# A change to a kernel

A Trainium2 kernel in raw Bass. Each change is traced through the code before it is run; then its result is given, and at the end why.

## The inputs

From the reference program:

~~~python
kernel_name = 'mk_conv_seq_d2_conv_nchw128_03a95c'
~~~

The reference program's inputs, by name, type and shape:

~~~text
x: float32 [32, 128, 64, 64]
L0_conv_od_weight: float32 [4, 128, 1, 3, 3]
L0_conv_fc_w: float32 [16, 128]
L0_conv_bn_gamma: float32 [16]
L0_conv_bn_beta: float32 [16]
L0_conv_bn_mean: float32 [16]
L0_conv_bn_var: float32 [16]
L0_conv_ch_w: float32 [128, 16]
L0_conv_ch_b: float32 [128]
L0_conv_sp_w: float32 [9, 16]
L0_conv_sp_b: float32 [9]
L0_conv_ke_w: float32 [4, 16]
L0_conv_ke_b: float32 [4]
L0_conv_b1_w: float32 [128, 128]
L0_conv_b1_b: float32 [128]
L0_conv_b2_w: float32 [128, 128]
L0_conv_b2_b: float32 [128]
L0_conv_ln_w: float32 [128]
L0_conv_ln_b: float32 [128]
L1_conv_W_in: float32 [128, 512]
L1_conv_conv_w: float32 [256, 2]
L1_conv_conv_b: float32 [256]
L1_conv_W_x: float32 [256, 40]
L1_conv_W_dt: float32 [8, 256]
L1_conv_b_dt: float32 [256]
L1_conv_A_log: float32 [256, 16]
L1_conv_D: float32 [256]
L1_conv_W_out: float32 [256, 128]
L1_conv_gn_gamma: float32 [128]
L1_conv_gn_beta: float32 [128]
~~~

## The kernel

This version passes the check below. Parts that the changes do not touch are left out, as marked.

~~~python
from contextlib import ExitStack
import concourse.bass as bass
import concourse.mybir as mybir
import numpy as np
F32 = mybir.dt.float32
BF16 = mybir.dt.bfloat16
ALU = mybir.AluOpType
ACT = mybir.ActivationFunctionType
AX = mybir.AxisListType
LN_EXP = "natural_log_exp_and_others"
P = 128
H = W = 64
L = H * W
T = 512
CH = L // T
ROWS = T // W
DI = 2
NS = 16
DSUB = P // NS
SUB = 2 * P // DSUB
SLOTS = SUB // 2
QUADS = SUB // 4
R = 8
NDBL = R + 2 * NS
KK = 4
AA = 16
TAPS = 9
HQ = 4
RD = 4
RX = 3
BN_EPS, LN_EPS, GN_EPS = 1e-5, 1e-6, 1e-5
GROUPS = 4
NJ = 4
NQ = NS // NJ
DG = 4
DW = P // DG
QUADS = DI * NQ
NT = QUADS * DG
RA = 3
HQ = 4
NB = 2
PE_XH, PE_Z, PE_DBL, PE_DT, PE_OUT = (1, 2), (3, 5), 7, 10, 18
PE_CONV = (8, 9, 11, 12, 13, 14, 15, 16, 17)
PE_Y, PE_GC, PE_VAR = 19, 24, 27
ACT_XZ, ACT_DBL, ACT_SP, ACT_DT, ACT_OUT = 5, 9, (12, 13, 14), 17, 23
ACT_CONV, ACT_GELU, ACT_SQ, ACT_RSTD = 18, 21, 26, 29
DVE_NORM, DVE_Y1, DVE_DT, DVE_Y0, DVE_GATE = 0, 8, 16, 24, 23
GN_STATS, GN_SUM, GN_MOM, GN_RSTD, GN_SCALE, GN_SILU = 24, 25, 25, 27, 28, 29
GN_ADD = {29: (0, 1, 2), 30: (3, 4, 5), 31: (6, 7)}
def subgroup(i):
    u = i // 2
    return u // 8, 2 * (u % 2) + i % 2, (u % 8) // 2
HURRIED = (15, 31)
BANK = [0, 1, 2]
for tile in range(3, NT):
    BANK.append(BANK[tile - (2 if tile in HURRIED else 4 if tile - 1 in HURRIED else 3)])
AGE = [2 if tile in HURRIED else 4 if (tile - 1) % NT in HURRIED else 3 for tile in range(NT)]
assert all(BANK[tile] == BANK[tile - AGE[tile]] for tile in range(NT))
BY_DVE = (0, 2, 3, 4, 6)
ND, SHARED, SPLIT = len(BY_DVE), 3, 2
PE_SHARED, DVE_SHARED = 6, 8
POOL_CHUNKS, POOL_SLOTS, ATT_CHUNK = (1, 2, 3, 4), (10, 11), CH - 3
ATT_FC, ATT_H, ATT_MM, ATT_SUM, ATT_EXP, ATT_WTS = 24, 25, 26, 28, 29, 31
def slot(q):
    return 1 + q // 2 % 2 if q % 2 else 0
def build_program(nc, a, out):
    B = a["x"].shape[0]
    x_d = a["x"].rearrange("b c h w -> b c (h w)")
    o_d = out.rearrange("b c h w -> b c (h w)")
    dt_d = nc.dram_tensor("dt_d", [2, DI, P, T], F32, kind="Internal").ap()
    dtx_d = nc.dram_tensor("dtx_d", [2, DI, P, T], F32, kind="Internal").ap()
    bc_d = nc.dram_tensor("bc_d", [2, 2 * NS, T], F32, kind="Internal").ap()
    ctx = ExitStack()
    with ctx:
        def sb(name, shape, dt=F32):
            return ctx.enter_context(nc.sbuf_tensor(name, shape, dt))
        def sem(name):
            return ctx.enter_context(nc.semaphore(name))
# ... lines 79 to 86 left out
        dsum = sb("dsum", [P, DW])
        bsel = sb("bsel", [NDBL + 1, NQ, P])
        part = sb("part", [P, CH])
        bn_s = sb("bn_s", [AA, 4])
        nch_b = sb("nch_b", [P, 1])
        h_att = sb("h_att", [AA, CH + 1])
        hrep = sb("hrep", [AA, P])
        att = sb("att", [P, 40])
        wts = sb("wts", [P, TAPS])
        diag = sb("diag", [P, TAPS, P])
        eps = sb("eps", [P, 3])
        x1 = sb("x1", [P, 1 + L])
        x1n = sb("x1n", [P, 1 + 2 * T])
        o = sb("o", [P, L])
        osum = sb("osum", [P, 2, CH])
        gst = sb("gst", [P, 2])
        gmv = sb("gmv", [P, 6])
        xin = sb("xin", [P, 2, (ROWS + 2) * W])
        gbuf = sb("gbuf", [P, T])
        sq = sb("sq", [P, T])
        ysb = sq
        xh = sb("xh", [P, 2, DI, T])
        sz = sb("sz", [P, 2, DI, T])
        dbl = sb("dbl", [64, 2, T])
        dt = sb("dt", [P, DI, T])
        sp = sb("sp", [P, DI, T])
        dtx = sp
        dt_rep = sb("dt_rep", [P, DI, DG, T])
        dtx_rep = sb("dtx_rep", [P, DI, DG, T])
        b_rep = sb("b_rep", [P, 2, NB, T])
        c_rep = sb("c_rep", [P, 2, NQ, T])
        dbx = sb("dbx", [P, 3, DG, T])
        hq = sb("hq", [P, HQ, DG, T])
        carry = sb("carry", [P, QUADS, DG])
        y = sb("y", [P, DI, T])
        spare = {"cw_rows": hq[:, 0, 0, :].rearrange("p (k m) -> p k m", k=2), "W_in": hq[:, 0, 1, :]}
        w.update(spare)
        ps_a = ctx.enter_context(nc.psum_tensor("ps_a", [P, RA, T], F32))
        ps_b = ctx.enter_context(nc.psum_tensor("ps_b", [P, T], F32))
        ps_acc = ctx.enter_context(nc.psum_tensor("ps_acc", [P, T], F32))
        pp = ctx.enter_context(nc.psum_tensor("pp", [P, 3, T], F32))
        def x1_cols(c, shift=0):
            c = c % CH
            return (x1n if c < 2 else x1)[:, 1 - shift + c * T:1 - shift + (c + 1) * T]
# ... lines 131 to 141 left out
             "z_mm z_done exp_done bsel_mm bmul_dve bmul_pool scan_done cmul_done carry_done "
             "sum_done yz_done out_mm o_done gst_done gmm_done gmv_done grs_done gsc_done silu_done "
             "fin_done stored lnv_done t_done t2_done dt_out dtx_out bc_out").split()]
        x_loaded = [x_loaded_even, sem("x_loaded_odd")]
        wait_taken, kept, att_step, a_loaded = sem("wait_taken"), sem("kept"), sem("att_step"), sem("a_loaded")
        first_done = sem("first_done")
        dt_repd = [sem("dt_repd_0"), sem("dt_repd_1")]
        dtx_repd = [sem("dtx_repd_0"), sem("dtx_repd_1")]
        bc_repd = [sem("bc_repd_even"), sem("bc_repd_odd")]
        n_weights = len(names) + 1
        block = ctx.enter_context(nc.Block())
        mm = nc.tensor.matmul
        @block.sync
        def _(sp_e):
            for k in range(CH):
                sp_e.dma_start(o[:, k * T:(k + 1) * T], x_d[0, :, k * T:(k + 1) * T]).then_inc(image_in, 16)
            for n in names:
                sp_e.dma_start(w[n][:], a[n]).then_inc(w_loaded, 16)
            sp_e.dma_start(Wz[:], a["W_in"][:, 2 * P:4 * P]).then_inc(w_loaded, 16)
            def load_pool(b, c):
                sp_e.wait_ge(x1_done, b * CH + c + 2)
                sp_e.sem_inc(wait_taken, 1)
                for k, dst in enumerate((gbuf, sq)):
                    col = (2 * POOL_CHUNKS.index(c) + k) * T
                    sp_e.dma_start(dst[:], x_d[bass.ds(b + 1, 1), :, col:col + T].rearrange("o c l -> (o c) l")
                                   ).then_inc(pool_in, 16)
            def load_x(b, c):
                if not (isinstance(b, int) and b * CH + c < 2):
                    sp_e.wait_ge(x1_done, b * CH + c - 1)
                    sp_e.sem_inc(wait_taken, 1)
                r0, r1 = max(ROWS * (c % CH) - 1, 0), min(ROWS * (c % CH + 1) + 1, H)
                d0 = r0 - (ROWS * (c % CH) - 1)
                sp_e.dma_start(xin[:, c % 2, d0 * W:(d0 + r1 - r0) * W],
                               x_d[bass.ds(b + c // CH, 1), :, r0 * W:r1 * W].rearrange("o c l -> (o c) l")
                               ).then_inc(x_loaded[c % 2], 16)
            def spread_bc(b, c):
                first = isinstance(b, int) and b * CH + c < 2
                sp_e.wait_ge(dbl_done, b * CH + c + 1)
                sp_e.sem_inc(wait_taken, 1)
                sp_e.dma_start(bc_d[c % 2], dbl[R:NDBL, c % 2, :]).then_inc(bc_out, 16)
                if not first:
                    sp_e.wait_ge(cmul_done, (b * CH + c - 1) * QUADS)
                    sp_e.sem_inc(wait_taken, 1)
                sp_e.wait_ge(bc_out, 16 * (b * CH + c + 1))
                sp_e.sem_inc(wait_taken, 1)
                rows = bc_d[c % 2].rearrange("(k m j) t -> k j m t", k=2, m=NQ)
                for j in range(NJ):
                    sp_e.dma_start(b_rep[DW * j:DW * j + DW, c % 2, :, :],
                                   rows[0, j, 1::2, :].unsqueeze(0).to_broadcast([DW, NB, T])).then_inc(bc_repd[c % 2], 16)
                for j in range(NJ):
                    sp_e.dma_start(c_rep[DW * j:DW * j + DW, c % 2, :, :],
                                   rows[1, j].unsqueeze(0).to_broadcast([DW, NQ, T])).then_inc(bc_repd[c % 2], 16)
            def spread_dt(b, c, d):
                if d == 0:
                    sp_e.wait_ge(dt_done, b * CH + c + 1)
                    sp_e.sem_inc(wait_taken, 1)
                    sp_e.dma_start(dt_d[c % 2].rearrange("d p t -> p d t"), dt[:]).then_inc(dt_out, 16)
                    sp_e.wait_ge(dt_out, 16 * (b * CH + c + 1))
                    sp_e.sem_inc(wait_taken, 1)
                if not (isinstance(b, int) and b * CH + c == 0):
                    sp_e.wait_ge(exp_done, (b * CH + c - 1) * NT + DG * NQ * (d + 1))
                    sp_e.sem_inc(wait_taken, 1)
                src = dt_d[c % 2, d].rearrange("(g w) t -> w g t", g=DG)
                for j in range(NJ):
                    sp_e.dma_start(dt_rep[DW * j:DW * j + DW, d, :, :], src).then_inc(dt_repd[d], 16)
            def spread_dtx(b, c, d):
                if d == 0:
                    sp_e.wait_ge(dtx_done, b * CH + c + 1)
                    sp_e.sem_inc(wait_taken, 1)
                    sp_e.dma_start(dtx_d[c % 2].rearrange("d p t -> p d t"), dtx[:]).then_inc(dtx_out, 16)
                    sp_e.wait_ge(dtx_out, 16 * (b * CH + c + 1))
                    sp_e.sem_inc(wait_taken, 1)
                if not (isinstance(b, int) and b * CH + c == 0):
                    sp_e.wait_ge(bmul_dve, (b * CH + c - 1) * ND + sum(q // NQ <= d for q in BY_DVE))
                    sp_e.sem_inc(wait_taken, 1)
                    sp_e.wait_ge(bmul_pool, (b * CH + c - 1) * (QUADS // 2) + 2 * (d + 1))
                    sp_e.sem_inc(wait_taken, 1)
                src = dtx_d[c % 2, d].rearrange("(g w) t -> w g t", g=DG)
                for j in range(NJ):
                    sp_e.dma_start(dtx_rep[DW * j:DW * j + DW, d, :, :], src).then_inc(dtx_repd[d], 16)
            def store(b):
                for k in range(4):
                    sp_e.wait_ge(fin_done, b * CH + 2 * (k + 1))
                    sp_e.sem_inc(wait_taken, 1)
                    sp_e.dma_start(o_d[bass.ds(b, 1), :, k * (L // 4):(k + 1) * (L // 4)].rearrange("o c l -> (o c) l"),
                                   o[:, k * (L // 4):(k + 1) * (L // 4)]).then_inc(stored, 16)
            def chunk(b, c, end):
                if c + 2 < end:
                    load_x(b, c + 2)
                if c in POOL_CHUNKS and end > CH:
                    load_pool(b, c)
                if c + 1 < end:
                    spread_bc(b, c + 1)
                    spread_dtx(b, c + 1, 0)
                    spread_dt(b, c + 1, 0)
                    spread_dtx(b, c + 1, 1)
                    spread_dt(b, c + 1, 1)
                if c == CH:
                    store(b)
            load_x(0, 0)
            load_x(0, 1)
            spread_bc(0, 0)
            for d in range(DI):
                spread_dtx(0, 0, d)
                spread_dt(0, 0, d)
            chunk(0, 0, CH + 3)
            with sp_e.Fori(0, B - 1, 1) as b:
                for c in range(1, CH + 1):
                    chunk(b, c, CH + 3)
# ... lines 251 to 255 left out
        def _(pe):
            pe.wait_ge(w_loaded, 16 * n_weights)
            def att_hidden(b):
                pe.wait_ge(pool_done, CH * (b + 1))
                mm(pp[0:AA, 1, 0:CH], w["fc_wT"][:], part[:], start=True, stop=True).then_inc(att_pe, 1)
            def att_heads(b):
                pe.wait_ge(att_act, 3 * b + 2)
                mm(pp[:, 1, 16:18], w["ch_wT"][:], hrep[:, 0:2], start=True, stop=True, skip_group_check=True)
                mm(pp[:, 1, 32:45], hrep[:], w["spke_wT"][:], start=True, stop=True,
                   skip_group_check=True).then_inc(att_pe, 1)
            def conv(b, c, t0, t1):
                taps = [4, 0, 1, 2, 3, 5, 6, 7, 8]
                rows = xin[:, c % 2, :].rearrange("p (r w) -> p r w", w=W)
                acc = pp[:, 2, :].rearrange("p (r w) -> p r w", w=W)
                for n in range(t0, t1):
                    kh, kw = divmod(taps[n], 3)
                    ra, rb = (1 if c % CH == 0 and kh == 0 else 0), (ROWS - 1 if c % CH == CH - 1 and kh == 2 else ROWS)
                    ca, cb = (1 if kw == 0 else 0), (W - 1 if kw == 2 else W)
                    last = mm(acc[:, ra:rb, ca:cb], diag[:, taps[n], :], rows[:, ra + kh:rb + kh, ca + kw - 1:cb + kw - 1],
                              start=(n == 0), stop=(n == TAPS - 1))
                if t1 == TAPS:
                    last.then_inc(conv_done, 1)
            def step_conv(b, c, t0, t1):
                if t0 == 0:
                    pe.wait_ge(x_loaded[c % 2], 16 * (b * (CH // 2) + c // 2 + 1))
                    if c % CH == 0:
                        pe.wait_ge(diag_ready, b + c // CH + 1)
                    if not (isinstance(b, int) and b * CH + c < 2):
                        pe.wait_ge(z_done, 2 * (b * CH + c - 1))
                conv(b, c, t0, t1)
            def step_y(b, c):
                pe.wait_ge(y_evac, b * CH + c + 1)
                if not (isinstance(b, int) and b * CH + c == 0):
                    pe.wait_ge(dt_done, b * CH + c)
                mm(pp[:, 2, :], w["b1T"][:], ysb[:], start=True, stop=True)
                mm(pp[:, 0, :], w["b2T"][:], ysb[:], start=True, stop=True).then_inc(y12_done, 1)
            def step_gc(b, c):
                pe.wait_ge(g_done, b * CH + c + 1)
                mm(pp[:, 2, :], w["center"][:], gbuf[:], start=True, stop=True).then_inc(gc_done, 1)
            def step_var(b, c):
                pe.wait_ge(sq_done, b * CH + c + 1)
                mm(pp[:, 0, :], w["ones"][:], sq[:], start=True, stop=True).then_inc(var_done, 1)
            def step_xh(b, c, d):
                if d == 0:
                    pe.wait_ge(x1_done, b * CH + c + 1)
                    if c == 2:
                        pe.wait_ge(kept, b + 1)
                elif not (isinstance(b, int) and b * CH + c < 3):
                    pe.wait_ge(o_done, b * CH + c - 2)
                mm(pp[:, d, :], W_taps[:, 1, d * P:(d + 1) * P], x1_cols(c), start=True, stop=False)
                mm(pp[:, d, :], W_taps[:, 0, d * P:(d + 1) * P], x1_cols(c, shift=1), start=False,
                   stop=True).then_inc(xh_mm, 1)
            def step_dbl(b, c):
                pe.wait_ge(xh_done, 2 * (b * CH + c + 1))
                if not (isinstance(b, int) and b * CH + c == 0):
                    pe.wait_ge(z_done, 2 * (b * CH + c))
                for d in range(DI):
                    last = mm(pp[0:NDBL, 0, :], w["Wx"][:, d, :], xh[:, c % 2, d, :], start=(d == 0), stop=(d == 1))
                last.then_inc(dbl_mm, 1)
            def step_dt(b, c):
                pe.wait_ge(dbl_done, b * CH + c + 1)
                for d in range(DI):
                    last = mm(pp[:, d, :], w["wdt"][:, d * P:(d + 1) * P], dbl[0:NDBL + 1, c % 2, :], start=True, stop=True)
                last.then_inc(dt_mm, 1)
            def step_z(b, c, d, alone=False):
                if d == 0:
                    pe.wait_ge(x1_done, b * CH + c + 1 + (0 if alone else 1))
                elif not alone:
                    pe.wait_ge(xh_done, 2 * (b * CH + c + 1) + 1)
                mm(pp[:, 2 - 2 * d, :], Wz[:, d * P:(d + 1) * P], x1_cols(c), start=True, stop=True).then_inc(z_mm, 1)
# ... lines 326 to 334 left out
            def group_sums(b):
                pe.wait_ge(gst_done, b + 1)
                mm(pp[:, 1, 0:2], w["gblock"][:], gst[:], start=True, stop=True).then_inc(gmm_done, 1)
            def select_b(b, c, q):
                n = (b * CH + c) * ND + BY_DVE.index(q)
                pe.wait_ge(dbl_done, b * CH + c + 1)
                if not (isinstance(n, int) and n == 0):
                    pe.wait_ge(bmul_dve, n)
                mm(ps_b[:], bsel[:, q % NQ, :], dbl[0:NDBL + 1, c % 2, :], start=True, stop=True).then_inc(bsel_mm, 1)
# ... lines 344 to 356 left out
            def chunk(b, c, end):
                for u in range(NT):
                    s, g = divmod(u, DG)
                    if g == 0 and s % 2 == 0:
                        if s + 2 < QUADS:
                            select_b(b, c, s + 2)
                        elif c + 1 < end:
                            select_b(b, c + 1, 0)
                    if u == PE_SHARED:
                        select_b(b, c, SHARED)
                    if c + 1 < end:
                        for d in range(DI):
                            if u == PE_XH[d]:
                                step_xh(b, c + 1, d)
                    for d in range(DI):
                        if u == PE_Z[d]:
                            step_z(b, c, d, alone=c + 1 >= end)
                    if g == 2:
                        if s >= 2:
                            sum_states(b, c, s - 2)
                        elif c:
                            sum_states(b, c - 1, s + QUADS - 2)
                    if c and u == PE_OUT:
                        step_out(b, c - 1, alone=c + 1 >= end)
                    if c + 1 < end:
                        if u == PE_DBL:
                            step_dbl(b, c + 1)
                        if u == PE_DT:
                            step_dt(b, c + 1)
                    if c + 2 < end:
                        for k in range(TAPS):
                            if u == PE_CONV[k]:
                                step_conv(b, c + 2, k, k + 1)
                        if u == PE_Y:
                            step_y(b, c + 2)
                        if u == PE_GC:
                            step_gc(b, c + 2)
                        if u == PE_VAR:
                            step_var(b, c + 2)
                    if c == CH and u == GN_SUM:
                        group_sums(b)
                    if c == ATT_CHUNK and end > CH:
                        if u == ATT_FC:
                            pe.wait_ge(o_done, b * CH + c)
                            att_hidden(b + 1)
                        if u == ATT_MM:
                            att_heads(b + 1)
            att_hidden(0)
            att_heads(0)
            step_conv(0, 0, 0, TAPS)
            step_y(0, 0)
            step_gc(0, 0)
            step_var(0, 0)
            step_xh(0, 0, 0)
            step_xh(0, 0, 1)
            step_dbl(0, 0)
            step_dt(0, 0)
            step_conv(0, 1, 0, TAPS)
            step_y(0, 1)
            step_gc(0, 1)
            step_var(0, 1)
            select_b(0, 0, 0)
            chunk(0, 0, CH + 3)
            with pe.Fori(0, B - 1, 1) as b:
# ... lines 421 to 430 left out
        def _(act):
            A = nc.scalar.activation
# ... lines 433 to 443 left out
            def pool_part(src, k):
                A(src, src, ACT.Identity, scale=1.0 / L, accum_out=part[:, k:k + 1]).then_inc(pool_done, 1)
            def att_relu(b):
                act.wait_ge(att_pe, 2 * b + 1)
                A(h_att[:, 0:CH], pp[0:AA, 1, 0:CH], ACT.Identity, accum_out=h_att[:, CH:CH + 1]).then_inc(att_act, 1)
                act.wait_ge(att_act, 3 * b + 1)
                A(hrep[:], h_att[:, CH:CH + 1].to_broadcast([AA, P]), ACT.Relu, scale=bn_s[:, 2:3],
                  bias=bn_s[:, 3:4]).then_inc(att_act, 1)
            def att_exp(b):
                act.wait_ge(att_dve, 3 * b + 3)
                A(ke, s13[:, 9:13], ACT.Exp, bias=kmx, accum_out=ksum)
                A(pp[:, 1, 48:57], s13[:, 0:9], ACT.Exp, scale=-1.0)
                A(ech, pp[:, 1, 16:17], ACT.Exp, scale=-1.0, bias=nch_b[:]).then_inc(att_act, 1)
            def evac_conv(b, c):
                act.wait_ge(conv_done, b * CH + c + 1)
                A(ysb[:], pp[:, 2, :], ACT.Copy).then_inc(y_evac, 1)
            def gelu(b, c):
                act.wait_ge(y12_done, b * CH + c + 1)
                A(gbuf[:], pp[:, 2, :], ACT.Gelu, bias=w["vec0"][:, 0:1]).then_inc(gelu_done, 1)
            def square(b, c):
                act.wait_ge(gc_done, b * CH + c + 1)
                if not (isinstance(b, int) and b * CH + c < 3):
                    act.wait_ge(o_done, b * CH + c - 2)
                A(sq[:], pp[:, 2, :], ACT.Square).then_inc(sq_done, 1)
            def rstd(b, c):
                act.wait_ge(var_done, b * CH + c + 1)
                A(sq[:], pp[:, 0, :], ACT.Ln, bias=eps[:, 1:2]).then_inc(lnv_done, 1)
                act.wait_ge(lnv_done, b * CH + c + 1)
                A(sq[:], sq[:], ACT.Exp, scale=-0.5).then_inc(rstd_done, 1)
            def silu_xh(b, c, d):
                act.wait_ge(xh_mm, 2 * (b * CH + c) + d + 1)
                A(xh[:, c % 2, d, :], pp[:, d, :], ACT.Silu, bias=w["cb"][:, d:d + 1]).then_inc(xh_done, 1)
# ... lines 476 to 493 left out
            def silu_z(b, c, d):
                act.wait_ge(z_mm, 2 * (b * CH + c) + d + 1)
                A(sz[:, c % 2, d, :], pp[:, 2 - 2 * d, :], ACT.Silu).then_inc(z_done, 1)
            def evac_out(b, c):
                act.wait_ge(out_mm, b * CH + c + 1)
                if c == 0:
                    act.wait_ge(stored, 64 * b + 16)
                A(o[:, c * T:(c + 1) * T], pp[:, 1, :], ACT.Identity, accum_out=osum[:, 0, c:c + 1])
                A(sq[:], pp[:, 1, :], ACT.Square, accum_out=osum[:, 1, c:c + 1]).then_inc(o_done, 1)
# ... lines 503 to 511 left out
            def add_carry(b, c, i):
                q, g = divmod(i, DG)
                m = (b * CH + c) * QUADS + q
                if g == 0:
                    if q % 2:
                        act.wait_ge(bmul_pool, (b * CH + c) * (QUADS // 2) + q // 2 + 1)
                    if q in BY_DVE:
                        act.wait_ge(bmul_dve, (b * CH + c) * ND + BY_DVE.index(q) + 1)
                    act.wait_ge(carry_done, m - QUADS + 1)
                act.wait_ge(exp_done, (b * CH + c) * NT + i + 1)
                first = dbx[:, slot(q), g, 0:1]
                A(first, ps_a[:, BANK[i], 0:1], ACT.Identity, scale=carry[:, q, g:g + 1], bias=first).then_inc(first_done, 1)
            def keep_carry(b, c, q):
                n = (b * CH + c) * QUADS + q
                act.wait_ge(scan_done, DG * (n + 1))
                A(carry[:, q, :].unsqueeze(2), hq[:, q % HQ, :, T - 1:T], ACT.Copy).then_inc(carry_done, 1)
            def group_rstd(b):
                act.wait_ge(gmv_done, 3 * b + 3)
                A(gmv[:, 2:3], gmv[:, 2:3], ACT.Ln, bias=eps[:, 2:3]).then_inc(grs_done, 1)
                act.wait_ge(grs_done, 2 * b + 1)
                A(gmv[:, 3:4], gmv[:, 2:3], ACT.Exp, scale=-0.5).then_inc(grs_done, 1)
            def group_silu(b):
                act.wait_ge(gsc_done, 2 * b + 2)
# ... lines 535 to 539 left out
                act.preload_act_table_set(LN_EXP)
            def evac_dt(b, c):
                act.wait_ge(dtx_done, b * CH + c + 1)
                if not (isinstance(b, int) and b * CH + c == 0):
                    act.wait_ge(dt_out, 16 * (b * CH + c))
                A(dt[:], pp[:, 0:2, :], ACT.Copy).then_inc(dt_done, 1)
            def make_diag(b):
                act.wait_ge(att_done, b + 1)
                for k in range(TAPS):
                    last = A(diag[:, k, :], w["ident"][:], ACT.Identity, scale=wts[:, k:k + 1])
                last.then_inc(diag_ready, 1)
            def keep_first(b):
                act.wait_ge(x1_done, b * CH + 2)
                A(x1[:, 1:1 + 2 * T], x1n[:, 1:1 + 2 * T], ACT.Copy).then_inc(kept, 1)
            def chunk(b, c, end):
                for u in range(NT):
                    s, g = divmod(u, DG)
                    if g == 0:
# ... lines 558 to 571 left out
                    elif c + 1 < end:
                        decay(b, c + 1, u + RA - NT)
                    if c and u == ACT_OUT:
                        evac_out(b, c - 1)
                    if c == 1 and u == 0:
                        keep_first(b)
                    if c in POOL_CHUNKS and end > CH and u in POOL_SLOTS:
                        k = POOL_SLOTS.index(u)
                        if k == 0:
                            act.wait_ge(pool_in, 32 * (b * len(POOL_CHUNKS) + c))
                        pool_part((gbuf, sq)[k][:], 2 * POOL_CHUNKS.index(c) + k)
                    if c == ATT_CHUNK and end > CH:
                        if u == ATT_H:
                            att_relu(b + 1)
                        if u == ATT_EXP:
                            att_exp(b + 1)
                    if c == CH - 2 and u == 0 and c + 2 < end:
                        act.wait_ge(conv_done, b * CH + CH)
                        make_diag(b + 1)
                    if u == ACT_XZ:
                        if c + 1 < end:
                            silu_xh(b, c + 1, 0)
                            silu_xh(b, c + 1, 1)
                        if c % CH:
                            add_carry(b, c, u + 3)
# ... lines 597 to 620 left out
            for k in range(CH):
                pool_part(o[:, k * T:(k + 1) * T], k)
            act.wait_ge(batch_done, 1)
            act.preload_act_table_set(LN_EXP)
            att_relu(0)
            att_exp(0)
            make_diag(0)
            evac_conv(0, 0)
            gelu(0, 0)
            act.preload_act_table_set(LN_EXP)
            square(0, 0)
            rstd(0, 0)
            silu_xh(0, 0, 0)
# ... lines 634 to 643 left out
            rstd(0, 1)
            act.wait_ge(a_loaded, 16 * DI * NJ * 4)
            A(A_neg[:], A_neg[:], ACT.Exp).then_inc(setup_act, 1)
            act.wait_ge(setup_act, 3)
            A(A_neg[:], A_neg[:], ACT.Copy, scale=-1.0).then_inc(setup_act, 1)
            act.wait_ge(setup_act, 4)
            for i in range(RA):
# ... lines 651 to 662 left out
        def _(dve):
            v = nc.vector
            for k, e in enumerate((BN_EPS, LN_EPS, GN_EPS)):
                v.memset(eps[:, k:k + 1], e).then_inc(consts_ready, 1)
            v.memset(dbl[:], 1.0).then_inc(consts_ready, 1)
            v.memset(x1n[:, 0:1], 0.0).then_inc(stored, 16)
            dve.wait_ge(w_loaded, 16 * n_weights)
            v.tensor_reduce(dsum[:].unsqueeze(2), w["ident"][:].rearrange("p (k m) -> p m k", k=NJ), AX.X, ALU.add)
            for m in range(NQ):
                v.tensor_copy(bsel[:, m, :].rearrange("r (j w) -> r j w", j=NJ),
                              w["ident"][0:NDBL + 1, R + NJ * m:R + NJ * m + NJ].unsqueeze(2).to_broadcast([NDBL + 1, NJ, DW]))
            for d in range(DI):
                v.tensor_scalar(D_diag[:, d, :], w["ident"][:], w["Dv"][:, d:d + 1], None, ALU.mult)
            dve.wait_ge(setup_act, 2)
            v.tensor_tensor(bn_s[:, 2:3], bn_s[:, 1:2], w["bn"][:, 0:1], ALU.mult).then_inc(t_done, 1)
# ... lines 678 to 686 left out
            def att_sums(b):
                dve.wait_ge(att_pe, 2 * b + 2)
                v.tensor_tensor(s13, pp[:, 1, 32:45], w["spke_b"][:], ALU.add).then_inc(att_dve, 1)
                dve.wait_ge(att_dve, 3 * b + 1)
                v.tensor_reduce(kmx, s13[:, 9:13], AX.X, ALU.max).then_inc(att_dve, 1)
                dve.wait_ge(att_dve, 3 * b + 2)
                v.tensor_scalar(kmx, kmx, -1.0, None, ALU.mult).then_inc(att_dve, 1)
            def att_weights(b):
                acc = pp[:, 1, 64:64 + TAPS]
                dve.wait_ge(att_act, 3 * b + 3)
                v.tensor_scalar(chs, ech, 1.0, ksum, ALU.add, ALU.mult).then_inc(att_step, 1)
                dve.wait_ge(att_step, 7 * b + 1)
                v.tensor_scalar(den9, pp[:, 1, 48:57], 1.0, chs, ALU.add, ALU.mult).then_inc(att_step, 1)
                v.tensor_scalar(acc, w["od"][:, 0, :], ke[:, 0:1], None, ALU.mult).then_inc(att_step, 1)
                dve.wait_ge(att_step, 7 * b + 2)
                v.reciprocal(den9, den9).then_inc(att_step, 1)
                for k in range(1, KK):
                    dve.wait_ge(att_step, 7 * b + 3 + k)
                    v.scalar_tensor_tensor(acc, w["od"][:, k, :], ke[:, k:k + 1], acc, ALU.mult, ALU.add).then_inc(att_step, 1)
                dve.wait_ge(att_step, 7 * b + 7)
                v.tensor_tensor(wts[:], acc, den9, ALU.mult).then_inc(att_done, 1)
            def gate(b, c):
                dve.wait_ge(gelu_done, b * CH + c + 1)
                v.scalar_tensor_tensor(gbuf[:], pp[:, 0, :], w["vec0"][:, 1:2], gbuf[:], ALU.add, ALU.mult).then_inc(g_done, 1)
            def norm(b, c):
                dve.wait_ge(rstd_done, b * CH + c + 1)
                v.scalar_tensor_tensor(pp[:, 2, :], pp[:, 2, :], w["vec0"][:, 2:3], sq[:], ALU.mult, ALU.mult).then_inc(t2_done, 1)
            def add_input(b, c):
                dve.wait_ge(t2_done, b * CH + c + 1)
                v.scalar_tensor_tensor(x1_cols(c), pp[:, 2, :], w["vec0"][:, 3:4],
                                       xin[:, c % 2, W:W + T], ALU.add, ALU.add).then_inc(x1_done, 1)
            def softplus(b, c):
                dve.wait_ge(sp_done, 3 * (b * CH + c + 1))
                v.scalar_tensor_tensor(pp[:, 0:2, :], pp[:, 0:2, :], 0.0, sp[:], ALU.max, ALU.add).then_inc(step_done, 1)
            def dt_x(b, c):
                dve.wait_ge(step_done, b * CH + c + 1)
                v.tensor_tensor(dtx[:], pp[:, 0:2, :], xh[:, c % 2, :, :], ALU.mult).then_inc(dtx_done, 1)
            def y_gate(b, c, d):
                dve.wait_ge(sum_done, (b * CH + c) * QUADS + NQ * (d + 1))
                dve.wait_ge(z_done, 2 * (b * CH + c) + d + 1)
                if d == 0 and not (isinstance(b, int) and b * CH + c == 0):
                    dve.wait_ge(out_mm, b * CH + c)
                v.tensor_tensor(y[:, d, :], ps_acc[:], sz[:, c % 2, d, :], ALU.mult).then_inc(yz_done, 1)
            def weigh_inputs(b, c, q):
                d = q // NQ
                dve.wait_ge(bsel_mm, (b * CH + c) * ND + BY_DVE.index(q) + 1)
                if q % NQ == 0:
                    dve.wait_ge(dtx_repd[d], 16 * NJ * (b * CH + c + 1))
                n = (b * CH + c) * QUADS + q
                if not (isinstance(n, int) and n < 4):
                    dve.wait_ge(scan_done, DG * (n - (3 if q == SHARED else 1)))
                elif n == 2:
                    dve.wait_ge(scan_done, DG)
                m = SPLIT if q == SHARED else DG
                v.tensor_tensor(dbx[:, slot(q), 0:m, :], dtx_rep[:, d, 0:m, :],
                                ps_b[:].unsqueeze(1).to_broadcast([P, m, T]), ALU.mult).then_inc(bmul_dve, 1)
            def scan(b, c, i):
                q, g = divmod(i, DG)
# ... lines 745 to 758 left out
            def group_stats(b):
                dve.wait_ge(o_done, b * CH + CH)
                v.tensor_reduce(gst[:].unsqueeze(2), osum[:], AX.X, ALU.add).then_inc(gst_done, 1)
# ... lines 762 to 769 left out
            def group_scale(b):
                dve.wait_ge(grs_done, 2 * b + 2)
                v.tensor_scalar(gmv[:, 4:5], gmv[:, 3:4], w["gn"][:, 0:1], None, ALU.mult).then_inc(gsc_done, 1)
                dve.wait_ge(gsc_done, 2 * b + 1)
                v.tensor_scalar(gmv[:, 5:6], gmv[:, 0:1], gmv[:, 4:5], w["gn"][:, 1:2], ALU.mult, ALU.add).then_inc(gsc_done, 1)
            def add_residual(b, k):
                s = slice(k * T, (k + 1) * T)
                dve.wait_ge(silu_done, CH * b + k + 1)
                v.tensor_tensor(o[:, s], pp[:, k % 2, :], x1[:, 1 + s.start:1 + s.stop], ALU.add).then_inc(fin_done, 1)
            def chunk(b, c, end):
                for u in range(NT):
                    s, g = divmod(u, DG)
                    scan(b, c, u)
                    if g == 1 and s % 2:
                        if s + 1 < QUADS:
                            weigh_inputs(b, c, s + 1)
                        elif c + 1 < end:
                            weigh_inputs(b, c + 1, 0)
                    if c and u == DVE_Y1:
                        y_gate(b, c - 1, 1)
                    if u == DVE_SHARED:
                        weigh_inputs(b, c, SHARED)
                    if u == DVE_Y0:
                        y_gate(b, c, 0)
                    if c + 1 < end:
                        if u == DVE_NORM:
                            norm(b, c + 1)
                            add_input(b, c + 1)
                        if u == DVE_DT:
                            softplus(b, c + 1)
                            dt_x(b, c + 1)
                    if c + 2 < end:
                        if u == DVE_GATE:
                            gate(b, c + 2)
                    if c == ATT_CHUNK and end > CH:
                        if u == ATT_SUM:
                            att_sums(b + 1)
                        if u == ATT_WTS:
                            att_weights(b + 1)
                    if c == CH:
                        if u == GN_STATS:
                            group_stats(b)
                        if u == GN_MOM:
                            group_moments(b)
                        if u == GN_SCALE:
                            group_scale(b)
                        for k in GN_ADD.get(u, ()):
                            add_residual(b, k)
# ... lines 818 to 838 left out
        @block.gpsimd
        def _(pool):
            g = nc.gpsimd
            def weigh_inputs(b, c, q):
                n = (b * CH + c) * QUADS + q
                d = q // NQ
                if q == 1:
                    pool.wait_ge(bc_repd[c % 2], 16 * 2 * NJ * (b * (CH // 2) + c // 2 + 1))
                if q % NQ == 1:
                    pool.wait_ge(dtx_repd[d], 16 * NJ * (b * CH + c + 1))
                if not (isinstance(n, int) and n < 4):
                    pool.wait_ge(scan_done, DG * (n - 3))
                m = SPLIT if q == SHARED else 0
                g.tensor_tensor(dbx[:, slot(q), m:, :], dtx_rep[:, d, m:, :],
                                b_rep[:, c % 2, q % NQ // 2, :].unsqueeze(1).to_broadcast([P, DG - m, T]),
                                ALU.mult).then_inc(bmul_pool, 1)
            def weigh_states(b, c, q):
                n = (b * CH + c) * QUADS + q
                quad = hq[:, q % HQ, :, :]
                pool.wait_ge(carry_done, n + 1)
                g.tensor_tensor(quad, quad, c_rep[:, c % 2, q % NQ, :].unsqueeze(1).to_broadcast([P, DG, T]),
                                ALU.mult).then_inc(cmul_done, 1)
            def chunk(b, c, end):
                for s in range(QUADS):
                    if s % 2 == 0:
                        weigh_inputs(b, c, s + 1)
                    if s:
                        weigh_states(b, c, s - 1)
                    elif c:
                        weigh_states(b, c - 1, QUADS - 1)
            pool.wait_ge(batch_done, 1)
            chunk(0, 0, CH + 3)
            with pool.Fori(0, B - 1, 1) as b:
                for c in range(1, CH + 1):
                    chunk(b, c, CH + 3)
            for c in range(1, CH):
                chunk(B - 1, c, CH)
# ... lines 876 to 920 left out
def kernel(**inputs):
# ... lines 922 to 925 left out
    args = {n: nc.dram_tensor(f"in_{n}", v.shape, mybir.dt.from_np(v.dtype), kind="ExternalInput").ap()
            for n, v in arrays.items()}
    out = nc.dram_tensor("out", arrays["x"].shape, F32, kind="ExternalOutput").ap()
# ... lines 929 to 932 left out
~~~

## The check

Each version is built for the chip and then run in the instruction-level simulator with its race detector on. The run must end, and the outputs must be finite and agree with the reference within bounds. A version can fail by a data race, a semaphore race, a deadlock, NaN or inf, wrong values, a read of memory that it has not written, or a refusal by the build. The simulator fills memory that was never written with NaN and refuses most reads of bytes that still belong to an earlier tile.

## Change 1, to the kernel above

~~~diff
--- before.py
+++ after.py
@@ -40,7 +40,7 @@
 HQ = 4
 NB = 2
 PE_XH, PE_Z, PE_DBL, PE_DT, PE_OUT = (1, 2), (3, 5), 7, 10, 18
-PE_CONV = (8, 9, 11, 12, 13, 14, 15, 16, 17)
+PE_CONV = (11, 12, 13)
 PE_Y, PE_GC, PE_VAR = 19, 24, 27
 ACT_XZ, ACT_DBL, ACT_SP, ACT_DT, ACT_OUT = 5, 9, (12, 13, 14), 17, 23
 ACT_CONV, ACT_GELU, ACT_SQ, ACT_RSTD = 18, 21, 26, 29
@@ -59,7 +59,8 @@
 BY_DVE = (0, 2, 3, 4, 6)
 ND, SHARED, SPLIT = len(BY_DVE), 3, 2
 PE_SHARED, DVE_SHARED = 6, 8
-POOL_CHUNKS, POOL_SLOTS, ATT_CHUNK = (1, 2, 3, 4), (10, 11), CH - 3
+POOL_CHUNKS, POOL_SLOTS, ATT_CHUNK = (1, 2, 3, 4), (10, 11), CH - 4
+TAP_SPREAD, TAP_MM, TAP_KEEP, TAP_DIAG = 24, 26, 28, (30, 31)
 ATT_FC, ATT_H, ATT_MM, ATT_SUM, ATT_EXP, ATT_WTS = 24, 25, 26, 28, 29, 31
 def slot(q):
     return 1 + q // 2 % 2 if q % 2 else 0
@@ -93,7 +94,10 @@
         hrep = sb("hrep", [AA, P])
         att = sb("att", [P, 40])
         wts = sb("wts", [P, TAPS])
-        diag = sb("diag", [P, TAPS, P])
+        gmask = sb("gmask", [P, GROUPS])
+        wspread = sb("wspread", [P, GROUPS, TAPS])
+        wsel = sb("wsel", [96, GROUPS, 3])
+        diag = sb("diag", [96, 3, GROUPS, DW])
         eps = sb("eps", [P, 3])
         x1 = sb("x1", [P, 1 + L])
         x1n = sb("x1n", [P, 1 + 2 * T])
@@ -101,7 +105,8 @@
         osum = sb("osum", [P, 2, CH])
         gst = sb("gst", [P, 2])
         gmv = sb("gmv", [P, 6])
-        xin = sb("xin", [P, 2, (ROWS + 2) * W])
+        xin = sb("xin", [P, 2, T])
+        xr = sb("xr", [96, GROUPS, T])
         gbuf = sb("gbuf", [P, T])
         sq = sb("sq", [P, T])
         ysb = sq
@@ -113,7 +118,7 @@
         dtx = sp
         dt_rep = sb("dt_rep", [P, DI, DG, T])
         dtx_rep = sb("dtx_rep", [P, DI, DG, T])
-        b_rep = sb("b_rep", [P, 2, NB, T])
+        b_rep = sb("b_rep", [P, NB, T])
         c_rep = sb("c_rep", [P, 2, NQ, T])
         dbx = sb("dbx", [P, 3, DG, T])
         hq = sb("hq", [P, HQ, DG, T])
@@ -145,6 +150,8 @@
         x_loaded = [x_loaded_even, sem("x_loaded_odd")]
         wait_taken, kept, att_step, a_loaded = sem("wait_taken"), sem("kept"), sem("att_step"), sem("a_loaded")
         first_done = sem("first_done")
+        xr_loaded, rows_zero = sem("xr_loaded"), sem("rows_zero")
+        b_repd = [sem("b_repd_1"), sem("b_repd_3")]
         dt_repd = [sem("dt_repd_0"), sem("dt_repd_1")]
         dtx_repd = [sem("dtx_repd_0"), sem("dtx_repd_1")]
         bc_repd = [sem("bc_repd_even"), sem("bc_repd_odd")]
@@ -169,11 +176,21 @@
                 if not (isinstance(b, int) and b * CH + c < 2):
                     sp_e.wait_ge(x1_done, b * CH + c - 1)
                     sp_e.sem_inc(wait_taken, 1)
-                r0, r1 = max(ROWS * (c % CH) - 1, 0), min(ROWS * (c % CH + 1) + 1, H)
-                d0 = r0 - (ROWS * (c % CH) - 1)
-                sp_e.dma_start(xin[:, c % 2, d0 * W:(d0 + r1 - r0) * W],
-                               x_d[bass.ds(b + c // CH, 1), :, r0 * W:r1 * W].rearrange("o c l -> (o c) l")
+                img = x_d[bass.ds(b + c // CH, 1), :, :]
+                r0 = ROWS * (c % CH)
+                sp_e.dma_start(xin[:, c % 2, :], img[:, :, r0 * W:(r0 + ROWS) * W].rearrange("o c l -> (o c) l")
                                ).then_inc(x_loaded[c % 2], 16)
+            def load_shifted(b, c):
+                if not (isinstance(b, int) and b * CH + c == 0):
+                    sp_e.wait_ge(conv_done, b * CH + c)
+                    sp_e.sem_inc(wait_taken, 1)
+                img = x_d[bass.ds(b + c // CH, 1), :, :]
+                r0 = ROWS * (c % CH) - 1
+                for j in range(3):
+                    ra, rb = max(r0 + j, 0), min(r0 + j + ROWS, H)
+                    sp_e.dma_start(xr[DW * j:DW * j + DW, :, (ra - r0 - j) * W:(rb - r0 - j) * W],
+                                   img[:, :, ra * W:rb * W].rearrange("o (g c) l -> (o c) g l", g=GROUPS)
+                                   ).then_inc(xr_loaded, 16)
             def spread_bc(b, c):
                 first = isinstance(b, int) and b * CH + c < 2
                 sp_e.wait_ge(dbl_done, b * CH + c + 1)
@@ -186,11 +203,16 @@
                 sp_e.sem_inc(wait_taken, 1)
                 rows = bc_d[c % 2].rearrange("(k m j) t -> k j m t", k=2, m=NQ)
                 for j in range(NJ):
-                    sp_e.dma_start(b_rep[DW * j:DW * j + DW, c % 2, :, :],
-                                   rows[0, j, 1::2, :].unsqueeze(0).to_broadcast([DW, NB, T])).then_inc(bc_repd[c % 2], 16)
-                for j in range(NJ):
                     sp_e.dma_start(c_rep[DW * j:DW * j + DW, c % 2, :, :],
                                    rows[1, j].unsqueeze(0).to_broadcast([DW, NQ, T])).then_inc(bc_repd[c % 2], 16)
+            def spread_b(b, c, k):
+                if not (isinstance(b, int) and b * CH + c == 0):
+                    sp_e.wait_ge(bmul_pool, (b * CH + c - 1) * (QUADS // 2) + 3 + k)
+                    sp_e.sem_inc(wait_taken, 1)
+                rows = bc_d[c % 2].rearrange("(k m j) t -> k j m t", k=2, m=NQ)
+                for j in range(NJ):
+                    sp_e.dma_start(b_rep[DW * j:DW * j + DW, k, :],
+                                   rows[0, j, 2 * k + 1, :].unsqueeze(0).to_broadcast([DW, T])).then_inc(b_repd[k], 16)
             def spread_dt(b, c, d):
                 if d == 0:
                     sp_e.wait_ge(dt_done, b * CH + c + 1)
@@ -228,19 +250,26 @@
             def chunk(b, c, end):
                 if c + 2 < end:
                     load_x(b, c + 2)
+                    load_shifted(b, c + 2)
                 if c in POOL_CHUNKS and end > CH:
                     load_pool(b, c)
                 if c + 1 < end:
                     spread_bc(b, c + 1)
                     spread_dtx(b, c + 1, 0)
                     spread_dt(b, c + 1, 0)
+                    spread_b(b, c + 1, 0)
                     spread_dtx(b, c + 1, 1)
+                    spread_b(b, c + 1, 1)
                     spread_dt(b, c + 1, 1)
                 if c == CH:
                     store(b)
             load_x(0, 0)
+            load_shifted(0, 0)
             load_x(0, 1)
+            load_shifted(0, 1)
             spread_bc(0, 0)
+            spread_b(0, 0, 0)
+            spread_b(0, 0, 1)
             for d in range(DI):
                 spread_dtx(0, 0, d)
                 spread_dt(0, 0, d)
@@ -263,26 +292,29 @@
                 mm(pp[:, 1, 16:18], w["ch_wT"][:], hrep[:, 0:2], start=True, stop=True, skip_group_check=True)
                 mm(pp[:, 1, 32:45], hrep[:], w["spke_wT"][:], start=True, stop=True,
                    skip_group_check=True).then_inc(att_pe, 1)
-            def conv(b, c, t0, t1):
-                taps = [4, 0, 1, 2, 3, 5, 6, 7, 8]
-                rows = xin[:, c % 2, :].rearrange("p (r w) -> p r w", w=W)
-                acc = pp[:, 2, :].rearrange("p (r w) -> p r w", w=W)
-                for n in range(t0, t1):
-                    kh, kw = divmod(taps[n], 3)
-                    ra, rb = (1 if c % CH == 0 and kh == 0 else 0), (ROWS - 1 if c % CH == CH - 1 and kh == 2 else ROWS)
-                    ca, cb = (1 if kw == 0 else 0), (W - 1 if kw == 2 else W)
-                    last = mm(acc[:, ra:rb, ca:cb], diag[:, taps[n], :], rows[:, ra + kh:rb + kh, ca + kw - 1:cb + kw - 1],
-                              start=(n == 0), stop=(n == TAPS - 1))
-                if t1 == TAPS:
-                    last.then_inc(conv_done, 1)
-            def step_conv(b, c, t0, t1):
-                if t0 == 0:
-                    pe.wait_ge(x_loaded[c % 2], 16 * (b * (CH // 2) + c // 2 + 1))
+            def spread_taps(b):
+                pe.wait_ge(diag_ready, 4 * b + 1)
+                for j in range(3):
+                    last = mm(pp[DW * j:DW * j + DW, 1, 64:64 + 3 * GROUPS], dsum[:], wspread[:, :, 3 * j:3 * j + 3],
+                              start=True, stop=True, skip_group_check=True)
+                last.then_inc(diag_ready, 1)
+            def step_conv(b, c, kw):
+                if kw == 1:
+                    pe.wait_ge(xr_loaded, 48 * (b * CH + c + 1))
+                    if c % CH == 0 or c % CH == CH - 1:
+                        pe.wait_ge(rows_zero, 2 * b + 2 * (c // CH) + 1 + (1 if c % CH else 0))
                     if c % CH == 0:
-                        pe.wait_ge(diag_ready, b + c // CH + 1)
+                        pe.wait_ge(diag_ready, 4 * (b + c // CH + 1))
                     if not (isinstance(b, int) and b * CH + c < 2):
                         pe.wait_ge(z_done, 2 * (b * CH + c - 1))
-                conv(b, c, t0, t1)
+                ca, cb = (1 if kw == 0 else 0), (W - 1 if kw == 2 else W)
+                for g in range(GROUPS):
+                    acc = pp[DW * g:DW * g + DW, 2, :].rearrange("p (r w) -> p r w", w=W)
+                    rows = xr[:, g, :].rearrange("p (r w) -> p r w", w=W)
+                    last = mm(acc[:, :, ca:cb], diag[:, kw, g, :], rows[:, :, ca + kw - 1:cb + kw - 1],
+                              start=(kw == 1), stop=(kw == 2), skip_group_check=True)
+                if kw == 2:
+                    last.then_inc(conv_done, 1)
             def step_y(b, c):
                 pe.wait_ge(y_evac, b * CH + c + 1)
                 if not (isinstance(b, int) and b * CH + c == 0):
@@ -384,9 +416,9 @@
                         if u == PE_DT:
                             step_dt(b, c + 1)
                     if c + 2 < end:
-                        for k in range(TAPS):
+                        for k in range(3):
                             if u == PE_CONV[k]:
-                                step_conv(b, c + 2, k, k + 1)
+                                step_conv(b, c + 2, (1, 0, 2)[k])
                         if u == PE_Y:
                             step_y(b, c + 2)
                         if u == PE_GC:
@@ -401,9 +433,13 @@
                             att_hidden(b + 1)
                         if u == ATT_MM:
                             att_heads(b + 1)
+                    if c == ATT_CHUNK + 1 and end > CH and u == TAP_MM:
+                        spread_taps(b + 1)
             att_hidden(0)
             att_heads(0)
-            step_conv(0, 0, 0, TAPS)
+            spread_taps(0)
+            for kw in (1, 0, 2):
+                step_conv(0, 0, kw)
             step_y(0, 0)
             step_gc(0, 0)
             step_var(0, 0)
@@ -411,7 +447,8 @@
             step_xh(0, 0, 1)
             step_dbl(0, 0)
             step_dt(0, 0)
-            step_conv(0, 1, 0, TAPS)
+            for kw in (1, 0, 2):
+                step_conv(0, 1, kw)
             step_y(0, 1)
             step_gc(0, 1)
             step_var(0, 1)
@@ -543,11 +580,30 @@
                 if not (isinstance(b, int) and b * CH + c == 0):
                     act.wait_ge(dt_out, 16 * (b * CH + c))
                 A(dt[:], pp[:, 0:2, :], ACT.Copy).then_inc(dt_done, 1)
-            def make_diag(b):
+            def mask_taps(b):
                 act.wait_ge(att_done, b + 1)
-                for k in range(TAPS):
-                    last = A(diag[:, k, :], w["ident"][:], ACT.Identity, scale=wts[:, k:k + 1])
+                for g in range(GROUPS):
+                    last = A(wspread[:, g, :], wts[:], ACT.Identity, scale=gmask[:, g:g + 1])
                 last.then_inc(diag_ready, 1)
+            def keep_taps(b):
+                act.wait_ge(diag_ready, 4 * b + 2)
+                A(wsel[:].rearrange("p g k -> p (g k)"), pp[0:96, 1, 64:64 + 3 * GROUPS], ACT.Copy).then_inc(diag_ready, 1)
+            def zero_rows(b, c):
+                if not (isinstance(b, int) and b * CH + c == 0):
+                    act.wait_ge(conv_done, b * CH + c)
+                j, row = (0, 0) if c % CH == 0 else (2, ROWS - 1)
+                half = slice(DW * j, DW * j + DW)
+                A(xr[half, :, row * W:row * W + W], w["ident"][half, 0:W].unsqueeze(1).to_broadcast([DW, GROUPS, W]),
+                  ACT.Copy, scale=0.0).then_inc(rows_zero, 1)
+            def make_diag(b, k):
+                act.wait_ge(diag_ready, 4 * b + 3)
+                if not isinstance(b, int):
+                    act.wait_ge(conv_done, b * CH)
+                for kw in ((0, 1), (2,))[k]:
+                    for g in range(GROUPS):
+                        last = A(diag[:, kw, g, :], dsum[0:96, :], ACT.Identity, scale=wsel[:, g, kw:kw + 1])
+                if k:
+                    last.then_inc(diag_ready, 1)
             def keep_first(b):
                 act.wait_ge(x1_done, b * CH + 2)
                 A(x1[:, 1:1 + 2 * T], x1n[:, 1:1 + 2 * T], ACT.Copy).then_inc(kept, 1)
@@ -575,6 +631,8 @@
                         evac_out(b, c - 1)
                     if c == 1 and u == 0:
                         keep_first(b)
+                    if u == 0 and c + 2 < end and (c + 2) % CH in (0, CH - 1):
+                        zero_rows(b, c + 2)
                     if c in POOL_CHUNKS and end > CH and u in POOL_SLOTS:
                         k = POOL_SLOTS.index(u)
                         if k == 0:
@@ -585,9 +643,13 @@
                             att_relu(b + 1)
                         if u == ATT_EXP:
                             att_exp(b + 1)
-                    if c == CH - 2 and u == 0 and c + 2 < end:
-                        act.wait_ge(conv_done, b * CH + CH)
-                        make_diag(b + 1)
+                    if c == ATT_CHUNK + 1 and end > CH:
+                        if u == TAP_SPREAD:
+                            mask_taps(b + 1)
+                        if u == TAP_KEEP:
+                            keep_taps(b + 1)
+                        if u in TAP_DIAG:
+                            make_diag(b + 1, TAP_DIAG.index(u))
                     if u == ACT_XZ:
                         if c + 1 < end:
                             silu_xh(b, c + 1, 0)
@@ -624,7 +686,11 @@
             act.preload_act_table_set(LN_EXP)
             att_relu(0)
             att_exp(0)
-            make_diag(0)
+            zero_rows(0, 0)
+            mask_taps(0)
+            keep_taps(0)
+            make_diag(0, 0)
+            make_diag(0, 1)
             evac_conv(0, 0)
             gelu(0, 0)
             act.preload_act_table_set(LN_EXP)
@@ -668,6 +734,7 @@
             v.memset(x1n[:, 0:1], 0.0).then_inc(stored, 16)
             dve.wait_ge(w_loaded, 16 * n_weights)
             v.tensor_reduce(dsum[:].unsqueeze(2), w["ident"][:].rearrange("p (k m) -> p m k", k=NJ), AX.X, ALU.add)
+            v.tensor_reduce(gmask[:].unsqueeze(2), w["ident"][:].rearrange("p (g m) -> p g m", g=GROUPS), AX.X, ALU.add)
             for m in range(NQ):
                 v.tensor_copy(bsel[:, m, :].rearrange("r (j w) -> r j w", j=NJ),
                               w["ident"][0:NDBL + 1, R + NJ * m:R + NJ * m + NJ].unsqueeze(2).to_broadcast([NDBL + 1, NJ, DW]))
@@ -714,7 +781,7 @@
             def add_input(b, c):
                 dve.wait_ge(t2_done, b * CH + c + 1)
                 v.scalar_tensor_tensor(x1_cols(c), pp[:, 2, :], w["vec0"][:, 3:4],
-                                       xin[:, c % 2, W:W + T], ALU.add, ALU.add).then_inc(x1_done, 1)
+                                       xin[:, c % 2, :], ALU.add, ALU.add).then_inc(x1_done, 1)
             def softplus(b, c):
                 dve.wait_ge(sp_done, 3 * (b * CH + c + 1))
                 v.scalar_tensor_tensor(pp[:, 0:2, :], pp[:, 0:2, :], 0.0, sp[:], ALU.max, ALU.add).then_inc(step_done, 1)
@@ -842,19 +909,21 @@
             def weigh_inputs(b, c, q):
                 n = (b * CH + c) * QUADS + q
                 d = q // NQ
-                if q == 1:
-                    pool.wait_ge(bc_repd[c % 2], 16 * 2 * NJ * (b * (CH // 2) + c // 2 + 1))
+                if q <= 3:
+                    pool.wait_ge(b_repd[q // 2], 16 * NJ * (b * CH + c + 1))
                 if q % NQ == 1:
                     pool.wait_ge(dtx_repd[d], 16 * NJ * (b * CH + c + 1))
                 if not (isinstance(n, int) and n < 4):
                     pool.wait_ge(scan_done, DG * (n - 3))
                 m = SPLIT if q == SHARED else 0
                 g.tensor_tensor(dbx[:, slot(q), m:, :], dtx_rep[:, d, m:, :],
-                                b_rep[:, c % 2, q % NQ // 2, :].unsqueeze(1).to_broadcast([P, DG - m, T]),
+                                b_rep[:, q % NQ // 2, :].unsqueeze(1).to_broadcast([P, DG - m, T]),
                                 ALU.mult).then_inc(bmul_pool, 1)
             def weigh_states(b, c, q):
                 n = (b * CH + c) * QUADS + q
                 quad = hq[:, q % HQ, :, :]
+                if q == 0:
+                    pool.wait_ge(bc_repd[c % 2], 16 * NJ * (b * (CH // 2) + c // 2 + 1))
                 pool.wait_ge(carry_done, n + 1)
                 g.tensor_tensor(quad, quad, c_rep[:, c % 2, q % NQ, :].unsqueeze(1).to_broadcast([P, DG, T]),
                                 ALU.mult).then_inc(cmul_done, 1)
~~~

### Trace

1. Hunks, in order.
- `PE_CONV` shrinks to (11, 12, 13); `ATT_CHUNK` becomes 4; `TAP_*` slots are added.
- `gmask`, `wspread`, `wsel` are new; `diag` becomes [96,3,4,32], `xin` [P,2,512], `xr` [96,4,512] is new, `b_rep` loses its parity index.
- New semaphores are `xr_loaded`, `rows_zero`, `b_repd`.
- SP: `load_x` loads only centre rows, `load_shifted` fills `xr`, `spread_b` leaves `spread_bc`, and the order in `chunk` and setup changes.
- PE: `spread_taps` is new, `step_conv` is rewritten over `xr`, and its `x_loaded` wait goes.
- ACT: `mask_taps`, `keep_taps`, `zero_rows` and a split `make_diag`.
- DVE: a `gmask` reduce, and `add_input` reads `xin[:, c % 2, :]`.
- Pool: `b_repd` waits, with `bc_repd` moved to `weigh_states` q=0.

2. Space. Per partition, `diag` goes 4608 to 1536, `xin` 5120 to 4096, `b_rep` 8192 to 4096, `xr` adds 8192, and the small tiles add 16+144+48. The net growth is 208 bytes. The total includes omitted `_layout` lines, so no sum can be formed.

3. Tap values. `gmask[p,g]` is 1 when p//32 = g, and `dsum[p,m]` is 1 when p%32 = m. `spread_taps` therefore gives, at partition 32j+m, column (g,k), the value `wts[32g+m, 3j+k]`. `make_diag` spreads that through `dsum[0:96]`, so `diag[32j+m, kw, g, m]` is the tap (kh=j, kw) of channel 32g+m. `xr[32j+m, g]` holds that channel shifted by j rows. The arithmetic agrees with the old convolution.

4. Do the four group matmuls destroy one another in bank 2? Each writes partitions 32g to 32g+31, one quadrant. The Trainium skill's PSUM page says `first_mm` clears the bank only on the quadrants written. `start=(kw == 1)` runs first with all 64 columns; kw 0 and 2 accumulate on 63. No clearing crosses groups.

5. Edge rows. For c=0, j=0: r0=-1, ra=0, rb=7, so the DMA fills rows 1 to 7 and `zero_rows` fills row 0. For c=7, j=2: r0=55, ra=57, rb=64, rows 0 to 6, and ACT fills row 7. The writes are disjoint. `rows_zero` waits are 1 for chunk 0, 2 for chunk 7, 3 for chunk 8 and 4 for b=1, c=7, equal to the increment order. ACT waits `conv_done >= b*CH+c` before zeroing, so earlier reads are over. The partition ranges start at 0 and 64, and `ident` is finite, so scale 0.0 gives zeros.

6. `diag_ready` has two incrementing engines. For b=0: ACT makes 1, PE waits 1 and makes 2, ACT waits 2 and makes 3, ACT waits 3 and makes 4. For b=1 the values are 5 to 8. `step_conv` for c=8 at b=0 waits 4*(0+1+1)=8. Each increment follows a wait for the previous one, so no ambiguity arises. Old `diag` readers are covered by `conv_done >= b*CH` with b+1 as argument, which is `conv(b,7)` at chunk 5, slots 11 to 13.

7. Can `step_xh(b,7,1)` at chunk 6 slot 2 overwrite bank 1 before `keep_taps` (chunk 5, slot 28) reads it? Its own `o_done` wait of b*CH+5 is met by slot 23 of chunk 5, too early. But `step_xh(b,7,0)` waits `x1_done` b*CH+8. That needs `norm(b,7)`, hence `rstd(b,7)` on ACT at slot 29, after slot 28 on a FIFO queue. Before it, `spread_taps` waits for `mask_taps` at slot 24, behind `evac_out` at slot 23. Bank 1 is covered, as far as the printed slot constants show.

8. Attention at chunk 4: `pool_part` runs at slots 10 and 11 of chunk 4, reaching CH*(b+2) increments before `ATT_FC` at slot 24. The bank guard `o_done >= b*CH+4` is met by `evac_out(b,3)` at slot 23. `att_weights` at slot 31 precedes DVE's `x1_done` for chunk 6, which gates the next `step_xh`. The move holds.

9. `b_rep` single buffer. Odd quads 1, 3, 5, 7 use slots 0, 1, 0, 1. `spread_b` for k=0 waits pool count 3 (quad 5), for k=1 count 4 (quad 7). The wait for c+1=1 is 3 or 4. Pool waits 64*(n+1) on `b_repd[k]` before its first use. The next overwrite of `bc_d[c % 2]` comes after count 4 of chunk c, by which time Pool has passed both `b_repd` waits and, at s=1, the `bc_repd` wait. SP meets no cycle: quads 5 and 7 of chunk c need only data already spread.

10. `xr` loads. Three DMAs add 48; PE waits 48*(n+1). `load_shifted(0,1)` waits `conv_done >= 1`, so its increments cannot help the wait of chunk 0. The read and overwrite of `xr` are ordered.

11. `xin`. The writer is `sp_e.dma_start(xin[:, c % 2, :], ...).then_inc(x_loaded[c % 2], 16)`. Its reader is now only `add_input` on DVE. Who waits for `x_loaded`? The old guard was `pe.wait_ge(x_loaded[c % 2], 16 * (b * (CH // 2) + c // 2 + 1))` in `step_conv`; DVE inherited it through `conv_done`, `y_evac`, and so on to `t2_done`. The diff deletes it and adds none. `norm` waits `rstd_done`, `add_input` waits `t2_done`, and neither names `x_loaded`.

12. Does `xr_loaded` cover it? For chunk 0, SP issues `load_x(0,0)` and then the three shifted loads. PE waits 48 on `xr_loaded`, which counts only the latter. The Trainium skill's DMA page says completion is not FIFO per issuing engine, and that the ordering available to the author is the DMA's own completion semaphore. Per-engine ordered increments do not rescue this: the 32-partition shifted loads and the 128-partition load need not share all engines' progress by any rule in the code, and the semaphore waited on is a different one.

13. Could another wait close it? `load_x(b,c+2)` waits `x1_done`, which guards the overwrite only. `load_pool`'s `pool_in` is another DMA. Middle trip c=3: `load_x(b,3)` at SP chunk 1, `add_input(b,3)` at DVE chunk 2 slot 0, again joined through `xr_loaded`. The DVE `chunk` is printed in full; `scan`, `group_moments` and some setup lines are omitted, but every printed route to `add_input` lacks the wait.

14. Weighing. Tap algebra, edge rows, `diag_ready`, bank 1, `b_rep` and `xr` close. The `xin` read has lost its load wait on every chunk, from chunk 0 on. By timing the data would probably have landed, so values may be right, yet the race detector should see a DMA write and a DVE read of the same SBUF bytes that nothing orders. The forecast is a data race at `add_input`.

Verdict before the run: it fails with a data race (chance of passing: 12 in 100).

### Result

The version passed the check.

## Why change 1 passed

A near version failed with a data race:

~~~text
RaceCondition: Serialization hazard (Pool instruction with Q7 core 4 writing SBUF partitions 64-79 then Pool instruction with Q7 core 0 writing SBUF partitions 64-79): the earlier instruction is Pool instruction #65 and engine Pool is only synchronized with Pool instructions through #63 when the current instruction issues; two Q7 cores both reading, or both writing, the same 16 SBUF partitions at the same time can corrupt data and hang the Pool engine (seen on trn2 hardware). Make the Pool engine wait for the earlier instruction's completion before it issues the current one.
Earlier instruction:
[cut]
~~~

From that version to this one:

~~~diff
--- before.py
+++ after.py
@@ -589,4 +589,11 @@
                 act.wait_ge(diag_ready, 4 * b + 2)
                 A(wsel[:].rearrange("p g k -> p (g k)"), pp[0:96, 1, 64:64 + 3 * GROUPS], ACT.Copy).then_inc(diag_ready, 1)
+            def zero_rows(b, c):
+                if not (isinstance(b, int) and b * CH + c == 0):
+                    act.wait_ge(conv_done, b * CH + c)
+                j, row = (0, 0) if c % CH == 0 else (2, ROWS - 1)
+                half = slice(DW * j, DW * j + DW)
+                A(xr[half, :, row * W:row * W + W], w["ident"][half, 0:W].unsqueeze(1).to_broadcast([DW, GROUPS, W]),
+                  ACT.Copy, scale=0.0).then_inc(rows_zero, 1)
             def make_diag(b, k):
                 act.wait_ge(diag_ready, 4 * b + 3)
@@ -625,4 +632,6 @@
                     if c == 1 and u == 0:
                         keep_first(b)
+                    if u == 0 and c + 2 < end and (c + 2) % CH in (0, CH - 1):
+                        zero_rows(b, c + 2)
                     if c in POOL_CHUNKS and end > CH and u in POOL_SLOTS:
                         k = POOL_SLOTS.index(u)
@@ -678,4 +687,5 @@
             att_relu(0)
             att_exp(0)
+            zero_rows(0, 0)
             mask_taps(0)
             keep_taps(0)
@@ -918,13 +928,6 @@
                 g.tensor_tensor(quad, quad, c_rep[:, c % 2, q % NQ, :].unsqueeze(1).to_broadcast([P, DG, T]),
                                 ALU.mult).then_inc(cmul_done, 1)
-            def zero_rows(b, c):
-                if not (isinstance(b, int) and b * CH + c == 0):
-                    pool.wait_ge(conv_done, b * CH + c)
-                j, row = (0, 0) if c % CH == 0 else (2, ROWS - 1)
-                g.memset(xr[DW * j:DW * j + DW, :, row * W:row * W + W], 0.0).then_inc(rows_zero, 1)
             def chunk(b, c, end):
                 for s in range(QUADS):
-                    if s == 0 and c + 2 < end and (c + 2) % CH in (0, CH - 1):
-                        zero_rows(b, c + 2)
                     if s % 2 == 0:
                         weigh_inputs(b, c, s + 1)
@@ -933,5 +936,4 @@
                     elif c:
                         weigh_states(b, c - 1, QUADS - 1)
-            zero_rows(0, 0)
             pool.wait_ge(batch_done, 1)
             chunk(0, 0, CH + 3)
~~~

The near version shows one place that had to be right: the engine that zeroes the `xr` edge rows. There Pool ran `g.memset(xr[DW * j:DW * j + DW, ...], 0.0)`. For c=7, j=2, so the operand starts at partition 64, and Q7 cores count from there: core 0 writes 64-79. Every other printed Pool compute operand starts at 0, where core 4 writes 64-79. The memset waited only on `conv_done`, not on the preceding Pool instruction. The message names cores 4 and 0 on partitions 64-79; its pair is likely a full-partition multiply and this memset. Its rule, seen on trn2, decides the case. Here `A(xr[half, ...], ..., ACT.Copy, scale=0.0)` does the work on ACT, and the printed Pool operands share one core map.

The other risk is `xin`, whose `x_loaded` wait was removed. By the Trainium skill's DMA page, an increment is strongly ordered after every earlier write of its SDMA engine. `load_x` (128 partitions) and each later shifted load (slowest dims 32) use k=16. PE's full `xr_loaded` count, 48 per chunk, therefore implies that the earlier `xin` load landed. DVE inherits this through `conv_done` down to `t2_done`. That this is why the detector stayed silent is likely.

The trace in hindsight. Step 12 went wrong. It held that "Per-engine ordered increments do not rescue this", assuming that the 32-partition loads might miss some engines. k was never computed: 128 and 32 are both divisible by 16, so both loads use all 16 engines. SP issues `load_x(b, c + 2)` before `load_shifted(b, c + 2)`, and PE waits for the full 48. The page's warning about a later k = 1 DMA does not fit these shapes. Step 11's facts are true: the wait on `x_loaded` is gone and none replaces it. Steps 13 and 14 repeat the error: step 13 sees the join through `xr_loaded` and gives it no weight, and step 14 says that nothing orders the write and the read.

Step 5 noted the partition starts 0 and 64, and its `rows_zero` values 1, 2, 3, 4 recount correctly. It did not ask what start 64 would mean on Pool, so the reason for using ACT was missed. The 208 bytes of step 2, and steps 6 and 9, stand on recount.

To carry over. When a DMA's own wait is removed but the full count of a later DMA from the same issuing engine is awaited, compute k for both from their slowest dims and check issue order before calling a race. When a Pool operand starts at another partition than its neighbours, check for a wait on the earlier Pool instruction.
